# A change to a kernel

A Trainium2 kernel in raw Bass. Each change is traced through the code before it is run; then its result is given, and at the end why.

## The inputs

From the reference program:

~~~python
kernel_name = 'mk_decoder_preln_d1_seqx_r8_3b52e6'
~~~

The reference program's inputs, by name, type and shape:

~~~text
x: float32 [16, 64, 256]
ctx_512: float32 [16, 64, 64]
L0_attn_wq_codes: float32 [256, 2048]
L0_attn_wq_scales: float32 [8, 2048]
L0_attn_bq: float32 [2048]
L0_attn_wk_codes: float32 [256, 2048]
L0_attn_wk_scales: float32 [8, 2048]
L0_attn_bk: float32 [2048]
L0_attn_wv_codes: float32 [256, 2048]
L0_attn_wv_scales: float32 [8, 2048]
L0_attn_bv: float32 [2048]
L0_attn_wo_codes: float32 [2048, 256]
L0_attn_wo_scales: float32 [64, 256]
L0_attn_bo: float32 [256]
L0_xattn_Wq: float32 [2048, 256]
L0_xattn_w_kc_q: float32 [16, 128, 192]
L0_xattn_w_kc_kv: float32 [16, 128, 64]
L0_xattn_W_qr: float32 [16, 192, 64]
L0_xattn_W_kr: float32 [16, 64, 64]
L0_xattn_Wo: float32 [256, 2048]
L0_ffn_Wg: float32 [16, 256]
L0_ffn_W1: float32 [16, 176, 256]
L0_ffn_W3: float32 [16, 176, 256]
L0_ffn_W2: float32 [16, 256, 176]
L0_ffn_Ws1: float32 [352, 256]
L0_ffn_Ws3: float32 [352, 256]
L0_ffn_Ws2: float32 [256, 352]
~~~

## The kernel

This version passes the check below. Parts that the changes do not touch are left out, as marked.

~~~python
from contextlib import ExitStack
import concourse.bass as bass
from concourse import mybir
F = mybir.dt.float32
R = mybir.dt.float32r
ALU = mybir.AluOpType
ACT = mybir.ActivationFunctionType
AX = mybir.AxisListType.X
NT = 8
NH = 16
NU = 18
INV_SQRT_D = 128.0 ** -0.5
class Lane:
    def __init__(self, eng, sem):
        self.eng, self.sem, self.n, self.seen = eng, sem, 0, {}
    def after(self, *events):
        for e in events:
            if e is None:
                continue
            who, sem, v = e
            if self.seen.get(who, 0) < v:
                self.eng.wait_ge(sem, v)
                self.seen[who] = v
        return self.eng
    def mark(self, ins):
        self.n += 1
        ins.then_inc(self.sem, 1)
        return (self.sem.name, self.sem, self.n)
class Bank:
    def __init__(self, ap):
        self.ap, self.read = ap, ()
class Ring:
    def __init__(self, items):
        self.items, self.i = items, 0
    def take(self):
        x = self.items[self.i % len(self.items)]
        self.i += 1
        return x
def program(nc, x, codes, scl, woc, wos, bq, bk, bv, bo, tabs, cks, tri, kvc, wqr, wkr, kckv, wot, wqx,
            kcq, wg, w13, w2, out):
    with ExitStack() as ctx:
        def sem(name):
            return ctx.enter_context(nc.semaphore(name))
        pe = Lane(nc.tensor, sem("s_pe"))
        ac = Lane(nc.scalar, sem("s_act"))
        dv = Lane(nc.vector, sem("s_dve"))
        po = Lane(nc.gpsimd, sem("s_pool"))
        sp = Lane(nc.sync, sem("s_sp"))
        def at(name, offset, shape, dt=F):
            return nc.alloc_sbuf_tensor_at(name, shape, dt, offset=offset)
        dma_sems = {}
        def load(lane, key, dst, src, *free):
            if key not in dma_sems:
                dma_sems[key] = [sem("d_" + key), 0]
            s = dma_sems[key]
            lane.after(*free)
            lane.eng.dma_start(dst, src).then_inc(s[0], 16)
            s[1] += 16
            return ("d_" + key, s[0], s[1])
        ofs = [(nc.sbuf_base + 31) // 32 * 32]
        def keep(name, shape, dt=F):
            n = 4
            for d in shape[1:]:
                n *= d
            n = (n + 31) // 32 * 32
            t = at(name, ofs[0], shape, dt)
            ofs[0] += n
            return t
# ... lines 69 to 91 left out
        MF = ofs[0]
        raw = [at(f"raw{i}", MF + 12288 * i, [128, 2, 3, 512]) for i in range(2)]
        Mb = at("Mb", MF, [128, 32, 128])
        Fb = at("Fb", MF + 16384, [128, 8, 256])
        R1 = MF + 24576
        W = at("W", R1, [128, 2, 3, 2048], R)
        Ah = at("Ah", R1, [128, 2, 2, 1536], R)
        Al = at("Al", R1 + 24576, [128, 2, 2, 1536], R)
        w2r = [at(f"w2r{i}", R1 + 3072 * i, [128, 3, 256]) for i in range(2)]
        w2h = [at(f"w2h{i}", R1 + 6144 + 3072 * i, [128, 3, 256], R) for i in range(2)]
        w2l = [at(f"w2l{i}", R1 + 12288 + 3072 * i, [128, 3, 256], R) for i in range(2)]
        sl = [at(f"sl{i}", R1 + 18432 + 1408 * i, [128, 2, 176]) for i in range(2)]
        gg = [at(f"gg{i}", R1 + 21248 + 1536 * i, [128, 384]) for i in range(2)]
        gTh = [at(f"gTh{i}", R1 + 24320 + 1536 * i, [128, 384], R) for i in range(2)]
        gTl = [at(f"gTl{i}", R1 + 27392 + 1536 * i, [128, 384], R) for i in range(2)]
        GB = R1 + 30464
        lgT = at("lgT", GB, [128, 512])
        c1 = at("c1", GB + 5120, [128, 1024])
        c2 = at("c2", GB + 9216, [128, 1024])
        lg = at("lg", GB + 13312, [128, 64])
        sc = at("sc", GB + 13568, [128, 64])
        mk = at("mk", GB + 13824, [128, 64])
        mk2 = at("mk2", GB + 14080, [128, 64])
        gm = at("gm", GB + 14336, [128, 16])
        gr = at("gr", GB + 14400, [128, 16])
        g4 = at("g4", GB + 14464, [128, 4])
        gs = at("gs", GB + 14528, [128, 16])
        comb = at("comb", GB + 14592, [128, NT, 16])
        assert GB + 15104 <= R1 + 49152
        R2 = R1 + 49152
        wo = at("wo", R2, [128, NH, 256], R)
        S2 = R2 + 16384
        sclB = at("sclB", S2, [128, 2, 3, 512])
        wor = at("wor", S2 + 12288, [128, 4, 256])
        wob = at("wob", S2 + 16384, [128, 4, 256])
        Mq = at("Mq", S2, [128, 32, 128])
        Mk = at("Mk", S2 + 16384, [128, 8, 128])
        Fk = at("Fk", S2, [128, NH, 64])
        Fo = at("Fo", S2 + 4096, [128, NH, 256])
        Aq = [at(f"Aq{i}", S2 + 7168 * i, [128, 4, 256]) for i in range(2)]
        Akc = [at(f"Akc{i}", S2 + 7168 * i + 4096, [128, 4, 192]) for i in range(2)]
        wgr = at("wgr", R2 + 33280, [128, 2, 128])
        wgh = at("wgh", R2 + 34304, [128, 2, 128], R)
        wgl = at("wgl", R2 + 35328, [128, 2, 128], R)
# ... lines 136 to 142 left out
        V = at("V", R3 + 16384, [128, 4, 512])
        Pb = at("Pb", R3 + 24576, [128, 16, 128])
        PT = [at(f"PT{i}", R3 + 32768 + 2048 * i, [128, 512]) for i in range(2)]
# ... lines 146 to 150 left out
        PX = at("PX", R3 + 36864, [128, 2, 8, 64])
        CT = at("CT", R3 + 40960, [128, 8, 128])
        kvr = at("kvr", R3 + 32768, [128, 16, 64])
        kvt = at("kvt", R3 + 36864, [128, 16, 64])
        kvu = sm[:, :].rearrange("p (b d) -> p b d", d=64)
        assert R3 + 45056 <= nc.sbuf_usable_end
        psum = nc.alloc_psum_tensor("psum", [128, 4096], F)
        banks = [Bank(psum[:, 512 * i:512 * i + 512]) for i in range(8)]
        ring = Ring([banks[i] for i in (0, 1, 4, 5)])
        SB = Bank(psum[:, 1024:2048])
        def b3(t2, c):
            return t2.rearrange("p (a c) -> p a c", c=c)
        def f32(ap):
            return ap.bitcast(F)
# ... lines 165 to 174 left out
        def load_w(hq, raw_free, scl_free, wo_free):
            e_scl[hq] = []
            for a, b in (((0, 2), (2, 3)) if hq == 0 else ((0, 3),)):
                ev = load(sp, f"raw{hq % 2}_{a}", raw[hq % 2][:, :, a:b, :], codes[hq][:, :, a:b, :], raw_free)
                for k in range(4):
                    es = load(sp, f"scl_{a}", sclB[32 * k:32 * k + 32, :, a:b, :],
                              scl[hq, k][:, a:b, :].partition_broadcast(32), scl_free)
                e_scl[hq].append((a, b, ev, es))
                if a == 0 and hq == 0:
                    e_x.append(load(sp, "x1", xs[:, 4:8, :], x[:, 4:8, :]))
            load(sp, "wor", wor[:, :, :], woc[hq], wo_free)
# ... lines 186 to 199 left out
        def weights(hq):
            for a, b, ev, es in e_scl[hq]:
                dv.after(ev, es)
                e_w[hq] = dv.mark(dv.eng.tensor_tensor(
                    W[:, :, a:b, 512 * hq:512 * hq + 512], raw[hq % 2][:, :, a:b, :], sclB[:, :, a:b, :], ALU.mult))
                if a == 0:
                    e_wqk[hq] = e_w[hq]
            dv.after(e_wor[hq])
            e_wo[hq] = dv.mark(dv.eng.tensor_tensor(wo[:, 4 * hq:4 * hq + 4, :], wor[:, :, :], wob[:, :, :],
                                                    ALU.mult))
        xh_read = [None] * 4
        e_xT = [None] * NT
        e_xh = [None] * NT
        def norm(tiles, ready):
            ev = {}
            for t, r in zip(tiles, ready):
                dv.after(r)
                ev[t] = dv.mark(dv.eng.bn_stats(bst[:, t % 4, 0:6], xs[:, t, :]))
            for t in tiles:
                dv.after(ev[t])
                ev[t] = dv.mark(dv.eng.bn_aggr(bst[:, t % 4, 6:8], bst[:, t % 4, 0:6]))
            for t in tiles:
                dv.after(ev[t])
                ev[t] = dv.mark(dv.eng.tensor_scalar(bst[:, t % 4, 7:8], bst[:, t % 4, 7:8], 1e-5, None, ALU.add))
            for t in tiles:
                po.after(ev[t], e_half)
                ev[t] = po.mark(po.eng.tensor_tensor(rst[:, t % 4:t % 4 + 1], bst[:, t % 4, 7:8], half[:, :],
                                                     ALU.pow))
            for t in tiles:
                i = t % 4
                dv.after(ev[t], xh_read[i])
                e_xh[t] = dv.mark(dv.eng.tensor_scalar(xh[:, i, :], xs[:, t, :], bst[:, i, 6:7], rst[:, i:i + 1],
                                                       ALU.subtract, ALU.mult))
        def norm_turn(t, xT_free=None):
            i = t % 4
            b = ring.take()
            pe.after(e_xh[t], e_id, *b.read)
            pe.eng.transpose(b.ap[:, 0:128], xh[:, i, 0:128], ident[:, :])
            e = pe.mark(pe.eng.transpose(b.ap[:, 128:256], xh[:, i, 128:256], ident[:, :]))
            xh_read[i] = e
            src = b3(b.ap[:, 0:256], 128)
            hi = xTh[:, :, 128 * t:128 * t + 128]
            ac.after(e, xT_free)
            e_hi = ac.mark(ac.eng.activation(hi, src, ACT.Copy))
            dv.after(e_hi)
            e = dv.mark(dv.eng.tensor_tensor(xTl[:, :, 128 * t:128 * t + 128], src, f32(hi), ALU.subtract))
            b.read = (e,)
            e_xT[t] = e
# ... lines 248 to 253 left out
        def project_qk(c):
            g, hq = divmod(c, 4)
            pe.after(e_wqk[hq], *[e_xT[4 * g + i] for i in range(4)])
            for h in range(4):
                for m in range(2):
                    b = ring.take()
                    pe.after(*b.read)
                    n = 0
# ... lines 262 to 267 left out
                    i = 4 * hq + h
                    if m == 0 or h < 3:
                        dst, bias, es = (qT, bqs, e_q) if m == 0 else (kT, bks, e_k)
                        ac.after(e, e_cst, qk_read[0])
                        es[h] = ac.mark(ac.eng.activation(dst[:, h, :], b.ap, ACT.Identity, bias=bias[:, i:i + 1]))
                        b.read = (es[h],)
                    else:
                        dv.after(e, e_cst, qk_read[0])
                        e_k[h] = dv.mark(dv.eng.tensor_scalar(kT[:, h, :], b.ap, bks[:, i:i + 1], None, ALU.add))
                        b.read = (e_k[h],)
                yield
        def project_v(c, tiles=range(4)):
            g, hq = divmod(c, 4)
# ... lines 281 to 301 left out
        e_exp = [None, None]
        def softmax(e_s, scale):
            ev = []
            for n in range(2):
# ... lines 306 to 319 left out
        def inverse_sums(n):
            g = slice(8 * n, 8 * n + 8)
            dv.after(e_exp[n], sm_read[0])
            e = dv.mark(dv.eng.tensor_reduce(sums[:, g], b3(sm[:, 512 * n:512 * n + 512], 64), AX, ALU.add))
            dv.after(e)
            dv.after(dv.mark(dv.eng.reciprocal(rs[:, g], sums[:, g])))
        def run(*parts):
            parts = list(parts)
            while parts:
                parts = [p for p in parts if next(p, parts) is not parts]
# ... lines 330 to 355 left out
        OB = [banks[6], banks[7]]
        def attend(c, more=None):
            g, hq = divmod(c, 4)
            e_pt, e_ot = [None] * 4, [None] * 4
            def turn(i):
                b = ring.take()
                pe.after(e_pb[i // 2], e_id, *b.read)
                for h in range(4):
                    ins = pe.eng.transpose(b.ap[:, 128 * h:128 * h + 128], Pb[:, 4 * i + h, :], ident[:, :])
                e = pe.mark(ins)
                pb_read[0] = e
                ac.after(e, pt_read[i % 2])
                e_pt[i] = ac.mark(ac.eng.activation(PT[i % 2][:, :], b.ap, ACT.Copy))
                b.read = (e_pt[i],)
# ... lines 370 to 384 left out
            def outs(i):
                b = OB[i // 2]
                pe.after(e_ot[i], e_wo[hq], *b.read)
                dst = b.ap[:, 256 * (i % 2):256 * (i % 2) + 256]
                for h in range(4):
                    for n, part in enumerate((OTh, OTl)):
                        ins = pe.eng.matmul(dst, part[i % 2][:, 128 * h:128 * h + 128], wo[:, 4 * hq + h, :],
                                            start=(hq == 0 and h == 0 and n == 0 and i % 2 == 0),
                                            stop=(hq == 3 and h == 3 and n == 1), skip_group_check=True)
                e = pe.mark(ins)
                ot_read[i % 2] = e
                return e
# ... lines 397 to 405 left out
            return e
        def add_rows(g, e_o, bs, also=None):
            out_ = []
            for i in range(4):
                b = bs[i // 2]
                dv.after(e_o, also)
                e = dv.mark(dv.eng.tensor_tensor(xs[:, 4 * g + i, :], b.ap[:, 256 * (i % 2):256 * (i % 2) + 256],
                                                 xs[:, 4 * g + i, :], ALU.add))
                b.read = (e,)
                out_.append(e)
            return out_
        def context():
# ... lines 418 to 432 left out
            for q in range(4):
# ... lines 434 to 437 left out
                ac.after(pe.mark(ins))
                ev = ac.mark(ac.eng.activation(kv1[:, 4 * q:4 * q + 4, :], b3(b.ap, 128), ACT.Copy))
                b.read = (ev,)
            return ev
        def bias_row():
# ... lines 443 to 445 left out
            e = dv.mark(dv.eng.tensor_tensor(bvl[:, :], bvs[:, :], f32(bvh[:, :]), ALU.subtract))
            b = ring.take()
            pe.after(e, *e_wo, *b.read)
            for h in range(NH):
                for n, part in enumerate((bvh, bvl)):
                    ins = pe.eng.matmul(b.ap[:, 0:256], part[:, h:h + 1].to_broadcast([128, 128]), wo[:, h, :],
                                        start=(h == 0 and n == 0), stop=(h == NH - 1 and n == 1))
            dv.after(pe.mark(ins))
            e = dv.mark(dv.eng.tensor_tensor(rowb[:, :], b.ap[:, 0:256], rowb[:, :], ALU.add))
            b.read = (e,)
            po.after(e, *e_xh)
            return po.mark(po.eng.tensor_tensor(xs[:, :, :], xs[:, :, :],
                                                rowb[:, :].unsqueeze(1).to_broadcast([128, NT, 256]), ALU.add))
        def query_key_blocks(free):
            load(sp, "mw", Mq[:, :, :], wqr, free)
            e = load(sp, "mw", Mk[:, :, :], wkr)
            for q in range(8):
                b = ring.take()
                pe.after(e, *b.read)
                for i in range(4):
# ... lines 466 to 469 left out
                ac.after(ep, e_w[2], e_w[3])
                ev = ac.mark(ac.eng.activation(Mb[:, 4 * q:4 * q + 4, :], b3(b.ap, 128), ACT.Copy))
                b.read = (ev,)
            return ep, ev
        def out_blocks(free):
            load(sp, "fw", Fk[:, :, :], kckv, free)
            e = load(sp, "fw", Fo[:, :, :], wot)
            for q in range(4):
                b = ring.take()
                pe.after(e, *b.read)
                for i in range(4):
# ... lines 481 to 485 left out
                ac.after(ep, e_w[3])
                ev = ac.mark(ac.eng.activation(Fb[:, 2 * q:2 * q + 2, :], b3(b.ap, 256), ACT.Copy))
                b.read = (ev,)
            return ep, ev
        e_aw = [None, None]
        def query_weights(free, w_free):
            read = [free, free]
            for q in range(4):
                load(sp, f"aw{q % 2}", Aq[q % 2][:, :, :], wqx[q], read[q % 2])
                e = load(sp, f"aw{q % 2}", Akc[q % 2][:, :, :], kcq[q])
                for i in range(4):
                    h = 4 * q + i
                    b = ring.take()
                    pe.after(e, *b.read)
                    for kt in range(2):
# ... lines 501 to 503 left out
                    for kt in range(2):
                        src = b3(b.ap[:, 192 * kt:192 * kt + 192], 96)
                        ac.after(ep, w_free)
                        ea = ac.mark(ac.eng.activation(Ah[:, kt, :, 96 * h:96 * h + 96], src, ACT.Copy))
                        dv.after(ea)
                    for kt in range(2):
                        src = b3(b.ap[:, 192 * kt:192 * kt + 192], 96)
                        ed = dv.mark(dv.eng.tensor_tensor(Al[:, kt, :, 96 * h:96 * h + 96], src,
                                                          f32(Ah[:, kt, :, 96 * h:96 * h + 96]), ALU.subtract))
                    b.read = (ed,)
                read[q % 2] = ep
                e_aw[:] = ep, ed
                yield
        tt_read = [None] * 4
        rp_read = [None] * 3
        e_rp = [None] * 12
        qp_read = [None, None]
        e_qp = [None, None]
        def rotate(g, j, e_a):
            bl, bh = ring.take(), ring.take()
            for half_, b in ((0, bl), (1, bh)):
                pe.after(e_a, *b.read, *[e_xT[4 * g + i] for i in range(4)])
                n = 0
                for kt in range(2):
                    for w, xp in ((Ah, xTh), (Ah, xTl), (Al, xTh)):
                        ins = pe.eng.matmul(b.ap, w[:, kt, half_, 128 * j:128 * j + 128],
                                            xp[:, kt, 512 * g:512 * g + 512], start=(n == 0), stop=(n == 5))
                        n += 1
                if half_ == 0:
                    e_lo = pe.mark(ins)
                else:
                    e_hi = pe.mark(ins)
            o = rp[j % 3]
            e_t = [None] * 4
            for n, (b, k, e) in enumerate(((bl, 0, e_lo), (bh, 1, e_hi), (bh, 2, e_hi), (bl, 3, e_lo))):
                dv.after(e, e_cst, tt_read[n])
                e_t[n] = dv.mark(dv.eng.tensor_tensor(
                    b3(tt[n][:, :], 64), b3(b.ap, 64),
                    tab[:, j % 3, k, :].unsqueeze(1).to_broadcast([128, 8, 64]), ALU.mult))
            bh.read = (e_t[2],)
            bl.read = (e_t[3],)
# ... lines 545 to 547 left out
            po.after(e_t[3])
            e = po.mark(po.eng.tensor_tensor(o[:, 1, :], tt[2][:, :], tt[3][:, :], ALU.add))
            tt_read[2] = tt_read[3] = e
            e_rp[j] = e
        def latent(g, hp, e_m):
            q, pair = divmod(hp, 2)
            j0 = 3 * q + pair
            b = ring.take()
            pe.after(e_m, e_rp[j0], e_rp[j0 + 1], *b.read)
            n = 0
            for kk in range(2):
                for half_ in range(2):
                    ins = pe.eng.matmul(b.ap, Mb[:, 4 * hp + 2 * kk + half_, :], rp[(j0 + kk) % 3][:, half_, :],
                                        start=(n == 0), stop=(n == 3))
                    n += 1
# ... lines 563 to 565 left out
            ac.after(e, qp_read[g])
            e = ac.mark(ac.eng.activation(qP[g][:, hp, :], b.ap, ACT.Copy))
            b.read = (e,)
            e_qp[g] = e
        px_read = [None]
        e_cp = [None, None]
        ct_read = [None]
        def cross_scores(t, e_kv):
            g, i = divmod(t, 4)
            pe.after(e_qp[g], e_kv, *SB.read)
            for q in range(2):
                for hp in range(8):
                    ins = pe.eng.matmul(SB.ap[64 * q:64 * q + 64, 128 * hp:128 * hp + 128],
                                        qP[g][:, hp, 128 * i + 64 * q:128 * i + 64 * q + 64], kv1[:, 2 * t + q, :],
                                        start=True, stop=True)
            e_s = pe.mark(ins)
            yield from softmax(e_s, 1.0)
            for n in range(2):
                inverse_sums(n)
                m3 = b3(sm[:, 512 * n:512 * n + 512], 64)
                e_cp[n] = dv.mark(dv.eng.tensor_tensor(
                    m3, m3, rs[:, 8 * n:8 * n + 8].unsqueeze(2).to_broadcast([128, 8, 64]), ALU.mult))
        e_px, e_ct = [None, None], [None, None]
        def cross_turn(t):
            for n in range(2):
                b = ring.take()
                pe.after(e_cp[n], *b.read)
                for k in range(4):
                    ins = pe.eng.transpose(b.ap[:, 128 * k:128 * k + 128],
                                           sm[:, 512 * n + 128 * k:512 * n + 128 * k + 128], ident[:, :])
                e = pe.mark(ins)
                sm_read[0] = e
                src = b.ap.rearrange("p (h b s) -> p b h s", b=2, s=64)
                dst = PX[:, :, 4 * n:4 * n + 4, :]
                if n == 0:
                    ac.after(e, px_read[0])
                    e_px[0] = ac.mark(ac.eng.activation(dst, src, ACT.Copy))
                else:
                    dv.after(e, px_read[0])
                    e_px[1] = dv.mark(dv.eng.tensor_copy(dst, src))
                b.read = (e_px[n],)
        def cross_values(t):
            for q in range(2):
                b = ring.take()
                pe.after(*e_px, *b.read)
                e = pe.mark(pe.eng.matmul(b.ap, kv2[:, 2 * t + q, :], PX[:, q, :, :].rearrange("p h s -> p (h s)"),
                                          start=True, stop=True))
                px_read[0] = e
                dst, src = CT[:, :, 64 * q:64 * q + 64], b3(b.ap, 64)
                if q == 0:
                    ac.after(e, ct_read[0])
                    e_ct[q] = ac.mark(ac.eng.activation(dst, src, ACT.Copy))
                else:
                    dv.after(e, ct_read[0])
                    e_ct[q] = dv.mark(dv.eng.tensor_copy(dst, src))
                b.read = (e_ct[q],)
        def cross_out(t, e_f):
            b = ring.take()
            pe.after(*e_ct, e_f, *b.read)
            for hp in range(8):
                ins = pe.eng.matmul(b.ap[:, 0:256], CT[:, hp, :], Fb[:, hp, :], start=(hp == 0), stop=(hp == 7))
            e = pe.mark(ins)
            ct_read[0] = e
            dv.after(e)
            e = dv.mark(dv.eng.tensor_tensor(xs[:, t, :], b.ap[:, 0:256], xs[:, t, :], ALU.add))
            b.read = (e,)
            norm((t,), (e,))
        NP = NU // 2
        G0, G1, NG = (0, 1, 2, 3), (4, 5, 6, 7), 4
        SEGS = [(p, G0) for p in range(NG)] + [(p, G1) for p in reversed(range(NG))]
        SEGS += [(p, G0 + G1) for p in range(NG, NP)]
        SLOT = [q % 2 if q < NG else (q - 1) % 2 for q in range(2 * NG)]
        SLOT += [(2 * NG - 1 + q) % 2 for q in range(NP - NG)]
        NS = len(SEGS)
        e_13r, e_2r, e_13, e_2 = [None] * NS, [None] * NS, [None] * NS, [None] * NS
        read13, read2 = [None] * NS, [None] * NS
        def load13(p, *free):
            e_13r[p] = load(sp, f"w13_{SLOT[p]}", w13r[SLOT[p]][:, :, :], w13[SEGS[p][0]], *free)
        def load2(p, *free):
            e_2r[p] = load(sp, f"w2_{SLOT[p]}", w2r[SLOT[p]][:, :, :], w2[SEGS[p][0]], *free)
        def split(p, read, e_r, raws, his, los, e_out, sub):
            s = SLOT[p]
            older = [read[q] for q in range(p) if SLOT[q] == s][-1:]
            ac.after(e_r[p], e_first, *older)
            e = ac.mark(ac.eng.activation(his[s][:, :, :], raws[s][:, :, :], ACT.Copy))
            sub.after(e)
            e_out[p] = sub.mark(sub.eng.tensor_tensor(los[s][:, :, :], raws[s][:, :, :], f32(his[s][:, :, :]),
                                                      ALU.subtract))
        def split13(p, sub=po):
            split(p, read13, e_13r, w13r, w13h, w13l, e_13, sub)
        def split2(p, sub=po):
            split(p, read2, e_2r, w2r, w2h, w2l, e_2, sub)
        e_comb = [None, None]
        gate_done = [None]
        def route(g, e_g):
            b = ring.take()
            pe.after(e_g, *b.read, *[e_xT[4 * g + i] for i in range(4)])
            n = 0
            for kt in range(2):
                for w, xp in ((wgh, xTh), (wgh, xTl), (wgl, xTh)):
                    ins = pe.eng.matmul(b.ap, w[:, kt, :], xp[:, kt, 512 * g:512 * g + 512], start=(n == 0),
                                        stop=(n == 5))
                    n += 1
            ac.after(pe.mark(ins), gate_done[0])
            e = ac.mark(ac.eng.activation(lgT[:, :], b.ap, ACT.Copy))
            b.read = (e,)
            b = ring.take()
            pe.after(e, *b.read)
            for i in range(4):
                ins = pe.eng.transpose(b.ap[:, 128 * i:128 * i + 128], lgT[:, 128 * i:128 * i + 128], ident[:, :])
            ev = pe.mark(ins)
            gate_done[0] = ev
            last = [ev]
            def step(ins):
                last[0] = dv.mark(ins)
                dv.after(last[0])
            dv.after(ev)
            src = b3(b.ap, 128)[:, :, 0:16]
            l3, s3, m3 = b3(lg[:, :], 16), b3(sc[:, :], 16), b3(mk2[:, :], 16)
            step(dv.eng.tensor_reduce(g4[:, :], src, AX, ALU.max))
            step(dv.eng.tensor_tensor(l3, src, g4[:, :].unsqueeze(2).to_broadcast([128, 4, 16]), ALU.subtract))
            b.read = (last[0],)
            ac.after(last[0])
            e = ac.mark(ac.eng.activation(lg[:, :], lg[:, :], ACT.Exp))
            dv.after(e)
            step(dv.eng.tensor_reduce(g4[:, :], l3, AX, ALU.add))
            step(dv.eng.reciprocal(g4[:, :], g4[:, :]))
            step(dv.eng.tensor_tensor(s3, l3, g4[:, :].unsqueeze(2).to_broadcast([128, 4, 16]), ALU.mult))
            step(dv.eng.tensor_reduce(gm[:, :], b3(sc[:, :], 4), AX, ALU.max))
            mine = b3(gm[:, :], 4).unsqueeze(3).to_broadcast([128, 4, 4, 4])
            other = b3(gm[:, :], 4).unsqueeze(2).to_broadcast([128, 4, 4, 4])
            a4 = c1[:, 0:64].rearrange("p (t a b) -> p t a b", a=4, b=4)
            b4 = c2[:, 0:64].rearrange("p (t a b) -> p t a b", a=4, b=4)
            step(dv.eng.tensor_tensor(a4, other, mine, ALU.is_gt))
            step(dv.eng.tensor_tensor(b4, other, mine, ALU.is_equal))
            tr = tris[:, 0:4, 0:4].unsqueeze(1).to_broadcast([128, 4, 4, 4])
            step(dv.eng.tensor_tensor(b4, b4, tr, ALU.mult))
            step(dv.eng.tensor_tensor(c1[:, 0:64], c1[:, 0:64], c2[:, 0:64], ALU.add))
            step(dv.eng.tensor_reduce(gr[:, :], b3(c1[:, 0:64], 4), AX, ALU.add))
            step(dv.eng.tensor_scalar(gr[:, :], gr[:, :], 2.0, None, ALU.is_lt))
            step(dv.eng.tensor_scalar(gs[:, :], gr[:, :], -1.0, None, ALU.add))
            step(dv.eng.tensor_tensor(b3(mk2[:, :], 4), b3(sc[:, :], 4),
                                      gr[:, :].unsqueeze(2).to_broadcast([128, 16, 4]), ALU.mult))
            step(dv.eng.tensor_tensor(b3(mk2[:, :], 4), b3(mk2[:, :], 4),
                                      gs[:, :].unsqueeze(2).to_broadcast([128, 16, 4]), ALU.add))
            mine = m3.unsqueeze(3).to_broadcast([128, 4, 16, 16])
            other = m3.unsqueeze(2).to_broadcast([128, 4, 16, 16])
            step(dv.eng.tensor_tensor(c1[:, :].rearrange("p (t a b) -> p t a b", a=16, b=16), other, mine,
                                      ALU.is_gt))
            step(dv.eng.tensor_tensor(c2[:, :].rearrange("p (t a b) -> p t a b", a=16, b=16), other, mine,
                                      ALU.is_equal))
            tr = tris[:, :, :].rearrange("p a b -> p (a b)").unsqueeze(1).to_broadcast([128, 4, 256])
            step(dv.eng.tensor_tensor(b3(c2[:, :], 256), b3(c2[:, :], 256), tr, ALU.mult))
            step(dv.eng.tensor_tensor(c1[:, :], c1[:, :], c2[:, :], ALU.add))
            step(dv.eng.tensor_reduce(mk[:, :], b3(c1[:, :], 16), AX, ALU.add))
            step(dv.eng.scalar_tensor_tensor(
                out=comb[:, 4 * g:4 * g + 4, :].rearrange("p t e -> p (t e)"), in0=mk[:, :], scalar=4.0,
                in1=sc[:, :], op0=ALU.is_lt, op1=ALU.mult))
            e_comb[g] = last[0]
        hB = Ring([banks[0], banks[1]])
        tB = Ring([banks[2], banks[3]])
        yB = [banks[i] for i in (4, 5, 6, 7)]
        sl_read, gg_read, gt_read = [None, None], [None, None], [None, None]
        e_gg, e_gt = {}, {}
        def hidden(n):
            q, t = seq[n]
            p, s = SEGS[q][0], SLOT[q]
            for u in range(2):
                b = hB.take()
                pe.after(e_13[q], e_xT[t], *b.read)
                k = 0
                for kt in range(2):
                    for xp, w in ((xTh, w13h), (xTh, w13l), (xTl, w13h)):
                        ins = pe.eng.matmul(b.ap[:, 0:352], xp[:, kt, 128 * t:128 * t + 128],
                                            w[s][:, kt, 352 * u:352 * u + 352], start=(k == 0), stop=(k == 5))
                        k += 1
                e = pe.mark(ins)
                if t == SEGS[q][1][-1] and u == 1:
                    read13[q] = e
                ac.after(e, sl_read[n % 2])
                e = ac.mark(ac.eng.activation(sl[n % 2][:, u, :], b.ap[:, 0:176], ACT.Silu))
                dv.after(e, gg_read[n % 2])
                dst = gg[n % 2][:, 176 * u:176 * u + 176]
                if p == 0:
                    e = dv.mark(dv.eng.tensor_tensor(dst, sl[n % 2][:, u, :], b.ap[:, 176:352], ALU.mult))
                else:
                    x_ = 2 * (p - 1) + u
                    dv.after(e_comb[t // 4])
                    e = dv.mark(dv.eng.scalar_tensor_tensor(
                        out=dst, in0=sl[n % 2][:, u, :], scalar=comb[:, t, x_:x_ + 1], in1=b.ap[:, 176:352],
                        op0=ALU.mult, op1=ALU.mult))
                b.read = (e,)
            sl_read[n % 2] = e
            e_gg[n] = e
        def turn_hidden(n):
            b = tB.take()
            pe.after(e_gg[n], e_ggz, *b.read)
            for c in range(3):
                ins = pe.eng.transpose(b.ap[:, 128 * c:128 * c + 128], gg[n % 2][:, 128 * c:128 * c + 128],
                                       ident[:, :])
            e = pe.mark(ins)
            gg_read[n % 2] = e
            ac.after(e, gt_read[n % 2])
            e = ac.mark(ac.eng.activation(gTh[n % 2][:, :], b.ap[:, 0:384], ACT.Copy))
            dv.after(e)
            e = dv.mark(dv.eng.tensor_tensor(gTl[n % 2][:, :], b.ap[:, 0:384], f32(gTh[n % 2][:, :]), ALU.subtract))
            b.read = (e,)
            e_gt[n] = e
        y_open = set()
        last_of = {t: max(q for q in range(NS) if t in SEGS[q][1]) for t in range(NT)}
        def down(n):
            q, t = seq[n]
            s = SLOT[q]
            b = yB[t // 2]
            pe.after(e_gt[n], e_2[q], *b.read)
            first = t // 2 not in y_open
            y_open.add(t // 2)
            dst = b.ap[:, 256 * (t % 2):256 * (t % 2) + 256]
            k = 0
            for c in range(3):
                for gp, w in ((gTh, w2h), (gTh, w2l), (gTl, w2h)):
                    ins = pe.eng.matmul(dst, gp[n % 2][:, 128 * c:128 * c + 128], w[s][:, c, :],
                                        start=(first and k == 0), stop=(q == last_of[t] and k == 8),
                                        skip_group_check=True)
                    k += 1
            e = pe.mark(ins)
            gt_read[n % 2] = e
            if t == SEGS[q][1][-1]:
                read2[q] = e
            if q == last_of[t]:
                e_y[t] = e
# ... lines 797 to 800 left out
        load_w(1, None, e_w[0], e_wo[0])
        run(project_qk(0))
        e_kv = context()
        norm(range(4, 8), (e_x[1],) * 4)
        project_v(0)
        for t in range(4, 8):
            norm_turn(t)
        for c in range(8):
            if c in (0, 1, 2):
                weights(c + 1)
                if c < 2:
                    load_w(c + 2, e_w[c], e_w[c + 1], e_wo[c + 1])
            run(scores(c), project_qk(c + 1) if c < 7 else query_weights(e_fp, e_proj[7]))
            e_o = attend(c, (lambda i: project_v(c + 1, (i,))) if c < 7 else None)
            if c == 3:
                e_rb = bias_row()
# ... lines 817 to 820 left out
            if c == 4:
                for t in range(4):
                    norm_turn(t, e_proj[3])
                e_fp, e_f = out_blocks(e_mp)
                e_wg = load(sp, "gate", wgr[:, :, :], wg, e_fp)
        e_ap, e_a = e_aw
        e_x2 = add_rows(1, e_o, OB)
        norm(range(4, 8), e_x2)
        ring.items = [banks[i] for i in (0, 1, 4, 5, 6, 7)]
        tt_read = list(v_read)
        qp_read = [qk_read[0], e_ap]
        rp_read = [ot_read[1]] * 3
        px_read[0] = ct_read[0] = ot_read[1]
        load13(0, e_ap, ot_read[1])
        def steps_of(g):
            done = 0
            for j in range(12):
                yield lambda j=j: rotate(g, j, e_a)
                while done < 8 and 3 * (done // 2) + done % 2 + 1 < j:
                    yield lambda hp=done: latent(g, hp, e_m)
                    done += 1
            while done < 8:
                yield lambda hp=done: latent(g, hp, e_m)
                done += 1
        for k, step in enumerate(steps_of(0)):
            step()
            if k in (2, 4, 6, 8):
                norm_turn(4 + k // 2 - 1, e_proj[7])
        def cross(g, fill, after_last, plan):
            def more(n):
                for _ in range(n):
                    step = next(fill, None)
                    if step:
                        step()
            last = None
            for t in range(4 * g, 4 * g + 4):
                part = cross_scores(t, e_kv)
                for n in plan[0]:
                    next(part, None)
                    more(n)
                for _ in part:
                    pass
                more(plan[1])
                cross_turn(t)
                if last is not None:
                    norm_turn(last, after_last())
                more(plan[2])
                cross_values(t)
                more(plan[3])
                cross_out(t, e_f)
                more(plan[4])
                last = t
            while step := next(fill, None):
                step()
            norm_turn(last, after_last())
        e_first = ot_read[1]
        dv.after(e_wg)
        e = dv.mark(dv.eng.tensor_copy(wgh[:, :, :], wgr[:, :, :]))
        dv.after(e)
        e_g = dv.mark(dv.eng.tensor_tensor(wgl[:, :, :], wgr[:, :, :], f32(wgh[:, :, :]), ALU.subtract))
        split13(0)
        cross(0, steps_of(1), lambda: e_qp[0], ((1, 1, 0), 1, 0, 1, 1))
        load2(0, e_qp[1])
        load13(1, e_qp[1])
        load2(1)
        load13(2, e_13[0])
        dv.after(e_qp[1])
        for i in range(2):
            e_ggz = dv.mark(dv.eng.memset(gg[i][:, 352:384], 0.0))
        e_first = e_qp[1]
        split2(0, dv)
        split13(1)
        split2(1)
        e_y = [None] * NT
        seq = [(q, t) for q in range(NS) for t in SEGS[q][1]]
        def prepare(n):
            q, t = seq[n]
            i = SEGS[q][1].index(t)
            if q + 1 == NG or q + 1 >= NS:
                return
            if i == 0 and q >= 1:
                prev = [r for r in range(q) if SLOT[r] == SLOT[q + 1] and e_2[r]][-1]
                if q + 1 != 2:
                    load13(q + 1, e_13[prev])
                load2(q + 1, e_2[prev])
            if i == 1 and q >= 1:
                split13(q + 1)
            if i == 2 and q >= 1:
                split2(q + 1)
        def expert_steps(a, b):
            for n in range(a, b):
                def one(n=n):
                    hidden(n)
                    prepare(n)
                def two(n=n):
                    if n >= 1:
                        turn_hidden(n - 1)
                    if n >= 2:
                        down(n - 2)
                yield one
                yield two
        hB = Ring([banks[0], banks[1]])
        tB = Ring([banks[6], banks[7]])
        ring.items = [banks[6], banks[7]]
        dv.after(e_tri)
        route(0, e_g)
        cross(1, expert_steps(0, 4 * NG), lambda: e_qp[1], ((2, 2, 1), 1, 0, 1, 1))
        route(1, e_g)
        tB = Ring([Bank(SB.ap[:, 0:512]), Bank(SB.ap[:, 512:1024])])
        for b in tB.items:
            b.read = SB.read
        for step in expert_steps(4 * NG, len(seq)):
            step()
        turn_hidden(len(seq) - 1)
        down(len(seq) - 2)
        down(len(seq) - 1)
        for t in range(NT):
            dv.after(e_y[t | 1])
            e = dv.mark(dv.eng.tensor_tensor(xs[:, t, :], yB[t // 2].ap[:, 256 * (t % 2):256 * (t % 2) + 256],
                                             xs[:, t, :], ALU.add))
            if t % 2:
                e_out = load(sp, "out", out[:, t - 1:t + 1, :], xs[:, t - 1:t + 1, :], e)
        sp.after(e_out)
def constants():
    import numpy as np
    f = np.float32
    def table(length, dim):
        inv = (f(1.0) / np.power(f(10000.0), np.arange(0, dim, 2, dtype=f) / f(dim))).astype(f)
        a = np.arange(length, dtype=f)[:, None] * inv[None, :]
        return np.repeat(np.sin(a).astype(f), 2, axis=-1), np.repeat(np.cos(a).astype(f), 2, axis=-1)
# ... lines 951 to 1018 left out
def kernel(**inputs):
# ... lines 1020 to 1022 left out
    from concourse.bass_utils import run_bass_kernel_spmd as _run
    arrays = layout({k: _np.asarray(v) for k, v in inputs.items()})
    nc = _bacc.Bacc("TRN2", target_bir_lowering=False, num_devices=1)
    ins, aps = {}, {}
    for name, a in arrays.items():
        ins[f"in_{name}"] = a
        aps[name] = nc.dram_tensor(f"in_{name}", a.shape, _mybir.dt.from_np(a.dtype), kind="ExternalInput").ap()
    out = nc.dram_tensor("out_0", (128, 8, 256), _mybir.dt.float32, kind="ExternalOutput").ap()
# ... lines 1031 to 1035 left out
~~~

## The check

Each version is built for the chip and then run in the instruction-level simulator with its race detector on. The run must end, and the outputs must be finite and agree with the reference within bounds. A version can fail by a data race, a semaphore race, a deadlock, NaN or inf, wrong values, a read of memory that it has not written, or a refusal by the build. The simulator fills memory that was never written with NaN and refuses most reads of bytes that still belong to an earlier tile. The race detector takes semaphore waits and drains, with what follows from them, as order. Queue order serves between TensorE's matmuls and transposes, except in the row-tile case below; on another engine it does not order a compute instruction's write after an earlier compute instruction's read, whatever the distance. It also counts as data races, when nothing orders them, two engines on one PSUM bank and 32-partition quadrant, reads included; two matmuls from different row tiles of one tiling mode into one bank and quadrant; and two Pool instructions in which different Q7 cores both read or both write the same 16 partitions, the cores being counted from each operand's start partition. A wait on an engine's compute instruction covers its earlier compute instructions. Most reads of SBUF or PSUM bytes last written under another tensor's name are refused, padding included.

## Change 1, to the kernel above

~~~diff
--- before.py
+++ after.py
@@ -117,7 +117,8 @@
         g4 = at("g4", GB + 14464, [128, 4])
         gs = at("gs", GB + 14528, [128, 16])
         comb = at("comb", GB + 14592, [128, NT, 16])
-        assert GB + 15104 <= R1 + 49152
+        combh = at("combh", GB + 15104, [128, 4, 16])
+        assert GB + 15104 + 256 <= R1 + 49152
         R2 = R1 + 49152
         wo = at("wo", R2, [128, NH, 256], R)
         S2 = R2 + 16384
@@ -597,12 +598,8 @@
                 sm_read[0] = e
                 src = b.ap.rearrange("p (h b s) -> p b h s", b=2, s=64)
                 dst = PX[:, :, 4 * n:4 * n + 4, :]
-                if n == 0:
-                    ac.after(e, px_read[0])
-                    e_px[0] = ac.mark(ac.eng.activation(dst, src, ACT.Copy))
-                else:
-                    dv.after(e, px_read[0])
-                    e_px[1] = dv.mark(dv.eng.tensor_copy(dst, src))
+                ac.after(e, px_read[0])
+                e_px[n] = ac.mark(ac.eng.activation(dst, src, ACT.Copy))
                 b.read = (e_px[n],)
         def cross_values(t):
             for q in range(2):
@@ -612,12 +609,8 @@
                                           start=True, stop=True))
                 px_read[0] = e
                 dst, src = CT[:, :, 64 * q:64 * q + 64], b3(b.ap, 64)
-                if q == 0:
-                    ac.after(e, ct_read[0])
-                    e_ct[q] = ac.mark(ac.eng.activation(dst, src, ACT.Copy))
-                else:
-                    dv.after(e, ct_read[0])
-                    e_ct[q] = dv.mark(dv.eng.tensor_copy(dst, src))
+                ac.after(e, ct_read[0])
+                e_ct[q] = ac.mark(ac.eng.activation(dst, src, ACT.Copy))
                 b.read = (e_ct[q],)
         def cross_out(t, e_f):
             b = ring.take()
@@ -632,10 +625,9 @@
             norm((t,), (e,))
         NP = NU // 2
         G0, G1, NG = (0, 1, 2, 3), (4, 5, 6, 7), 4
-        SEGS = [(p, G0) for p in range(NG)] + [(p, G1) for p in reversed(range(NG))]
+        SEGS = [(p, G) for G in (G0, G1) for p in range(NG)]
         SEGS += [(p, G0 + G1) for p in range(NG, NP)]
-        SLOT = [q % 2 if q < NG else (q - 1) % 2 for q in range(2 * NG)]
-        SLOT += [(2 * NG - 1 + q) % 2 for q in range(NP - NG)]
+        SLOT = [q % 2 for q in range(len(SEGS))]
         NS = len(SEGS)
         e_13r, e_2r, e_13, e_2 = [None] * NS, [None] * NS, [None] * NS, [None] * NS
         read13, read2 = [None] * NS, [None] * NS
@@ -669,6 +661,7 @@
             ac.after(pe.mark(ins), gate_done[0])
             e = ac.mark(ac.eng.activation(lgT[:, :], b.ap, ACT.Copy))
             b.read = (e,)
+            yield
             b = ring.take()
             pe.after(e, *b.read)
             for i in range(4):
@@ -691,6 +684,7 @@
             step(dv.eng.tensor_reduce(g4[:, :], l3, AX, ALU.add))
             step(dv.eng.reciprocal(g4[:, :], g4[:, :]))
             step(dv.eng.tensor_tensor(s3, l3, g4[:, :].unsqueeze(2).to_broadcast([128, 4, 16]), ALU.mult))
+            yield
             step(dv.eng.tensor_reduce(gm[:, :], b3(sc[:, :], 4), AX, ALU.max))
             mine = b3(gm[:, :], 4).unsqueeze(3).to_broadcast([128, 4, 4, 4])
             other = b3(gm[:, :], 4).unsqueeze(2).to_broadcast([128, 4, 4, 4])
@@ -708,12 +702,14 @@
                                       gr[:, :].unsqueeze(2).to_broadcast([128, 16, 4]), ALU.mult))
             step(dv.eng.tensor_tensor(b3(mk2[:, :], 4), b3(mk2[:, :], 4),
                                       gs[:, :].unsqueeze(2).to_broadcast([128, 16, 4]), ALU.add))
+            yield
             mine = m3.unsqueeze(3).to_broadcast([128, 4, 16, 16])
             other = m3.unsqueeze(2).to_broadcast([128, 4, 16, 16])
             step(dv.eng.tensor_tensor(c1[:, :].rearrange("p (t a b) -> p t a b", a=16, b=16), other, mine,
                                       ALU.is_gt))
             step(dv.eng.tensor_tensor(c2[:, :].rearrange("p (t a b) -> p t a b", a=16, b=16), other, mine,
                                       ALU.is_equal))
+            yield
             tr = tris[:, :, :].rearrange("p a b -> p (a b)").unsqueeze(1).to_broadcast([128, 4, 256])
             step(dv.eng.tensor_tensor(b3(c2[:, :], 256), b3(c2[:, :], 256), tr, ALU.mult))
             step(dv.eng.tensor_tensor(c1[:, :], c1[:, :], c2[:, :], ALU.add))
@@ -721,6 +717,8 @@
             step(dv.eng.scalar_tensor_tensor(
                 out=comb[:, 4 * g:4 * g + 4, :].rearrange("p t e -> p (t e)"), in0=mk[:, :], scalar=4.0,
                 in1=sc[:, :], op0=ALU.is_lt, op1=ALU.mult))
+            if g == 0:
+                step(dv.eng.tensor_scalar(combh[:, :, :], comb[:, 0:4, :], 0.5, None, ALU.mult))
             e_comb[g] = last[0]
         hB = Ring([banks[0], banks[1]])
         tB = Ring([banks[2], banks[3]])
@@ -742,17 +740,28 @@
                 e = pe.mark(ins)
                 if t == SEGS[q][1][-1] and u == 1:
                     read13[q] = e
+                half_ = q < NG
+                part = sl[n % 2][:, u, :]
                 ac.after(e, sl_read[n % 2])
-                e = ac.mark(ac.eng.activation(sl[n % 2][:, u, :], b.ap[:, 0:176], ACT.Silu))
+                if half_:
+                    e = ac.mark(ac.eng.activation(part, b.ap[:, 0:176], ACT.Tanh, scale=0.5))
+                    dv.after(e)
+                    e = dv.mark(dv.eng.scalar_tensor_tensor(out=part, in0=part, scalar=1.0, in1=b.ap[:, 0:176],
+                                                            op0=ALU.add, op1=ALU.mult))
+                else:
+                    e = ac.mark(ac.eng.activation(part, b.ap[:, 0:176], ACT.Silu))
                 dv.after(e, gg_read[n % 2])
                 dst = gg[n % 2][:, 176 * u:176 * u + 176]
-                if p == 0:
-                    e = dv.mark(dv.eng.tensor_tensor(dst, sl[n % 2][:, u, :], b.ap[:, 176:352], ALU.mult))
+                if p == 0 and half_:
+                    e = dv.mark(dv.eng.scalar_tensor_tensor(out=dst, in0=part, scalar=0.5, in1=b.ap[:, 176:352],
+                                                            op0=ALU.mult, op1=ALU.mult))
+                elif p == 0:
+                    e = dv.mark(dv.eng.tensor_tensor(dst, part, b.ap[:, 176:352], ALU.mult))
                 else:
                     x_ = 2 * (p - 1) + u
                     dv.after(e_comb[t // 4])
                     e = dv.mark(dv.eng.scalar_tensor_tensor(
-                        out=dst, in0=sl[n % 2][:, u, :], scalar=comb[:, t, x_:x_ + 1], in1=b.ap[:, 176:352],
+                        out=dst, in0=part, scalar=(combh if half_ else comb)[:, t, x_:x_ + 1], in1=b.ap[:, 176:352],
                         op0=ALU.mult, op1=ALU.mult))
                 b.read = (e,)
             sl_read[n % 2] = e
@@ -854,21 +863,16 @@
                         step()
             last = None
             for t in range(4 * g, 4 * g + 4):
-                part = cross_scores(t, e_kv)
-                for n in plan[0]:
-                    next(part, None)
-                    more(n)
-                for _ in part:
-                    pass
-                more(plan[1])
+                run(cross_scores(t, e_kv))
+                more(plan[0])
                 cross_turn(t)
                 if last is not None:
                     norm_turn(last, after_last())
+                more(plan[1])
+                cross_values(t)
                 more(plan[2])
-                cross_values(t)
+                cross_out(t, e_f)
                 more(plan[3])
-                cross_out(t, e_f)
-                more(plan[4])
                 last = t
             while step := next(fill, None):
                 step()
@@ -879,7 +883,7 @@
         dv.after(e)
         e_g = dv.mark(dv.eng.tensor_tensor(wgl[:, :, :], wgr[:, :, :], f32(wgh[:, :, :]), ALU.subtract))
         split13(0)
-        cross(0, steps_of(1), lambda: e_qp[0], ((1, 1, 0), 1, 0, 1, 1))
+        cross(0, steps_of(1), lambda: e_qp[0], (3, 0, 1, 1))
         load2(0, e_qp[1])
         load13(1, e_qp[1])
         load2(1)
@@ -888,15 +892,12 @@
         for i in range(2):
             e_ggz = dv.mark(dv.eng.memset(gg[i][:, 352:384], 0.0))
         e_first = e_qp[1]
-        split2(0, dv)
-        split13(1)
-        split2(1)
         e_y = [None] * NT
         seq = [(q, t) for q in range(NS) for t in SEGS[q][1]]
         def prepare(n):
             q, t = seq[n]
             i = SEGS[q][1].index(t)
-            if q + 1 == NG or q + 1 >= NS:
+            if q + 1 >= NS:
                 return
             if i == 0 and q >= 1:
                 prev = [r for r in range(q) if SLOT[r] == SLOT[q + 1] and e_2[r]][-1]
@@ -907,7 +908,7 @@
                 split13(q + 1)
             if i == 2 and q >= 1:
                 split2(q + 1)
-        def expert_steps(a, b):
+        def expert_steps(a, b, also):
             for n in range(a, b):
                 def one(n=n):
                     hidden(n)
@@ -919,17 +920,33 @@
                         down(n - 2)
                 yield one
                 yield two
+                if n in also:
+                    yield also[n]
         hB = Ring([banks[0], banks[1]])
         tB = Ring([banks[6], banks[7]])
         ring.items = [banks[6], banks[7]]
         dv.after(e_tri)
-        route(0, e_g)
-        cross(1, expert_steps(0, 4 * NG), lambda: e_qp[1], ((2, 2, 1), 1, 0, 1, 1))
-        route(1, e_g)
+        r0, r1 = route(0, e_g), route(1, e_g)
+        def early(n):
+            if n == 0:
+                split2(0)
+                split13(1)
+                next(r0)
+                next(r0)
+            elif n == 1:
+                split2(1)
+                next(r0)
+            else:
+                next(r0, None)
+                if n == 3:
+                    next(r0, None)
+        cross(1, expert_steps(0, 4 * NG, {n: (lambda n=n: early(n)) for n in range(4)}), lambda: e_qp[1],
+              (5, 2, 1, 1))
         tB = Ring([Bank(SB.ap[:, 0:512]), Bank(SB.ap[:, 512:1024])])
         for b in tB.items:
             b.read = SB.read
-        for step in expert_steps(4 * NG, len(seq)):
+        ring.items = tB.items
+        for step in expert_steps(4 * NG, len(seq), {4 * NG + n: (lambda: next(r1, None)) for n in range(5)}):
             step()
         turn_hidden(len(seq) - 1)
         down(len(seq) - 2)
~~~

### Trace

1. Hunks in order.
- `combh` is added at GB+15104, 256 bytes, and the assert is raised.
- `cross_turn` and `cross_values`: both PSUM evacuations move to ACT (PX, CT).
- `SEGS` and `SLOT`: group 1 runs p = 0..3 forwards and slots alternate as q % 2.
- `route` becomes a generator with four `yield`s and, for g == 0, writes `combh`.
- `hidden`: for q < 4 it uses Tanh plus a DVE product, with `combh` as the scale; otherwise Silu and `comb`.
- `cross`: scores run at once and the plan has four numbers.
- The early splits leave the setup code. `prepare` no longer skips q + 1 == 4.
- `expert_steps` takes `also`, a table of extra steps. `early` drives r0; r1 is driven from n = 16 on; `ring.items` becomes the two halves of SB.

2. Space of `combh`. GB = R1 + 30464, so it ends at R1 + 30464 + 15360 = R1 + 45824, under R1 + 49152. It overlaps no printed neighbour, because `comb` is 8·16·4 = 512 bytes and ends at GB + 15104. The assert holds.

3. PX and CT on ACT. `ac.after(e, px_read[0])` waits for the PE transpose and for the last PE reader of PX. Likewise `ct_read[0]` covers CT. `b.read` gets the ACT event, and `pe.after(*e_px, ...)` waits for both entries. ACT may read PSUM and write SBUF in fp32. The removed DVE waits belonged only to the removed copies. Closed.

4. Weight slots. Could a load overwrite a raw slot still being read? At q = 1, i = 0 (n = 4), `prev` is 0 for q + 1 = 2; `load13(2, e_13[0])` was already issued and `load2(2, e_2[0])` follows. `e_2[0]` exists because `early(0)`, yielded after n = 0, calls `split2(0)`. At q = 4 (n = 16), q + 1 = 5 takes slot 1 and prev = 3, whose `e_13[3]` and `e_2[3]` were set at n = 9 and n = 10. At q = 11, q + 1 = 12 takes slot 0 and prev = 10. At q = 12, q + 1 = NS = 13 returns. The events are subtracts that waited on the ACT read of the same raw tile, so both raw reads are done.

5. Split tiles. Is `read2[q-1]` set when `split2(q+1)` takes it as `older`? For q = 1, i = 2 is n = 6; `read2[0]` is set by `down(3)`, called in `two` of n = 5. For q = 8, i = 2 is n = 34; `down(31)` came in `two` of n = 33. `read13[q-1]` is set by the last `hidden` of that segment. Closed. The first uses also hold: `hidden(4)` finds `e_13[1]` from `early(0)`, and `down(4)`, in `two` of n = 6, finds `e_2[1]` from `early(1)`.

6. The arithmetic of `hidden`. silu(x) = 0.5·x·(1 + tanh(x/2)). The first DVE op gives (tanh + 1)·x; the factor 0.5 comes from `scalar=0.5` for p == 0 and from `combh` = 0.5·comb otherwise. `dv.after(e, gg_read[n % 2])` waits on the in-place product, and `sl_read` is the final DVE event. `half_` means q < 4, so t is 0..3 and fits `combh`'s four rows. Each DVE op has one PSUM tensor input, as the Trainium skill's PSUM page requires.

7. The trips of r0. `route` yields after the lgT copy, after s3, after the `gs` step and after the 16×16 `is_equal`. That is four yields, so five `next` calls finish it. `early(0)` makes calls one and two, `early(1)` the third, `early(2)` the fourth, and `early(3)` the fifth plus a harmless sixth. All come before `hidden(4)`, the first with p = 1. So `e_comb[0]`, `comb[:, 0:4]` and `combh` are written and waited on first.

8. The banks of r1. `ring.items = tB.items` shares the same Bank objects, so `b.read` travels with them and starts from `SB.read`. Each take sets `b.read` before the next `yield`. Group 1's `down` writes banks 6 and 7 only after `tB` and the ring have left them. Closed.

9. The trips of r1. Is `comb[:, 4:8]` written before its first read? The table is `{4 * NG + n: (lambda: next(r1, None)) for n in range(5)}`, keys 16 to 20, and no other line advances r1. In `expert_steps` the extra step is yielded after `one` and `two` of the same n. So the calls fall after n = 16 (yield 1), 17 (yield 2), 18 (yield 3), 19 (yield 4) and 20 (the end).
The sequence is q = 0..3 over G0 for n = 0..15; q = 4 is (0, G1) for n = 16..19; q = 5 is (1, G1) from n = 20.
`hidden(20)` therefore has t = 4, p = 1 and q = 5, so `half_` is false. It reaches `dv.after(e_comb[t // 4])`, where `e_comb[1]` is still None and `after` skips None. It then emits `scalar_tensor_tensor` with `comb[:, 4, 0:1]`, and for u = 1 `comb[:, 4, 1:2]`. The write to `comb[:, 4:8, :]` is emitted only in the extra step that follows `two` of n = 20.

10. What those bytes hold. `comb[:, 4, 0]` starts at GB + 14592 + 256 = R1 + 45312. `Al` covers R1 + 24576 to R1 + 49152, and the printed `query_weights` loop writes all 16·96 = 1536 columns of each of its blocks. `route(0)` wrote only `comb[:, 0:4]`. Nothing printed later covers these bytes under the name `comb`. So the operand's bytes were last written under `Al`, which the simulator refuses to read.

11. Could this show first as a race? The later `comb` write is on DVE behind `step` waits on DVE events issued after `hidden(20)`'s reads, and such a wait covers those earlier instructions. The write is ordered after the read, so the fault is order in program text and not a race. The earlier `Al` writes are also DVE, long since waited on.

12. Left-out lines in `attend`, `scores`, `softmax` and others are untouched by this step and do not advance r1. Weighing: the slots, banks and new `combh` close, while step 9 is certain on every schedule because it is emission order. The forecast is a refused read at `hidden(20)`, of `comb` rows for tile 4 whose bytes still belong to `Al`; wrong values would be the result only if that read were allowed.

Verdict before the run: it reads memory that it has not written, or goes out of bounds (chance of passing: 3 in 100).

### Result

The version read memory that it had not written, or went out of bounds.

~~~text
RuntimeError: Attempt to read data for sbuf tensor comb_104 (id: 61) accessed memory that's potentially conflicting with
  - Al_78 (line 50, 
~~~

## Trying a fix

Steps 9 and 10 found this fault: `comb_104` is `comb`, read by `hidden(20)`, and `Al_78` is `Al`, the earlier owner; the message is cut after "line 50,". The fifth advance of `r1` must be emitted before `hidden(20)`, so the first moves ahead of the loop.

~~~diff
--- before.py
+++ after.py
@@ -947,5 +947,6 @@
             b.read = SB.read
         ring.items = tB.items
-        for step in expert_steps(4 * NG, len(seq), {4 * NG + n: (lambda: next(r1, None)) for n in range(5)}):
+        next(r1)
+        for step in expert_steps(4 * NG, len(seq), {4 * NG + n: (lambda: next(r1, None)) for n in range(4)}):
             step()
         turn_hidden(len(seq) - 1)
~~~

One advance before the loop and four after n = 16 to 19 make the five that `route` needs, so `comb[:, 4:8]` and `e_comb[1]` exist before `hidden(20)`. The first advance follows the last `norm_turn` and takes a half of SB guarded by `SB.read`. No space is added. A second fault hidden by the refused read, perhaps against a left-out line or in the Tanh values, remains the main risk. Chance of passing: 88 in 100.

The patched version passed the check.

The run confirms that the patch cures the order: one advance before the loop and four after n = 16 to 19 finish `route(1, e_g)` before `hidden(20)`. The second fault that the forecast allowed for did not show. The change is kept; only the first advance is no longer placed between expert steps. `r0` needs no mending, since its calls end at n = 3. The patched version was not run on a chip.

## Why change 1 failed

The rule that decides the case is the check's own: most reads of bytes last written under another tensor's name are refused, and `hidden(20)`'s read of `comb` is one of them. No wait guarded the read, because `after` skips an event that is `None`. Before the change `route(1, e_g)` was a plain call ahead of the second expert loop, so its write and its event came before every reader in that loop.

A chip would be harmed too (not run): the code would scale tile 4's expert output by leftover `Al` values, with no wait to stop it.

The trace in hindsight. The forecast before the first run was right. Step 9 decided it by counting calls against the first reader, and step 10 named the owner of the bytes; both hold. Recounted: `comb` tile 4 starts at GB + 14848 = R1 + 45312, `combh` ends at R1 + 45824, and four yields need five calls. The result agrees with step 11, which ruled out a race. Step 2 is too wide where it says that `combh` overlaps no printed neighbour: its bytes also lie within `Al` and `W`, and its reads are allowed because `route(0, e_g)` writes it before `hidden(4)` reads it. Step 10 rested on the printed writes of `Al` in `query_weights`; its left-out lines were not needed. The patched version's pass bears out that the slots, banks and `combh`, which the trace closed, hid no second fault that the check finds.

To carry over. When a routine is cut into generator parts driven from a step table, count its `next` calls against the emission of the first consumer: an event that is still `None` is silently skipped by `after`.
